# A change to a kernel

A Trainium2 kernel in raw Bass. Each change is traced through the code before it is run; then its result is given, and at the end why.

## The inputs

The reference program's inputs, by name, type and shape:

~~~text
x: float32 [32, 256, 512]
ctx_512: float32 [32, 256, 256]
L0_xattn_Wq: float32 [512, 512]
L0_xattn_bq: float32 [512]
L0_xattn_Wk: float32 [256, 512]
L0_xattn_bk: float32 [512]
L0_xattn_Wv: float32 [256, 512]
L0_xattn_bv: float32 [512]
L0_xattn_gamma: float32 [512]
L0_xattn_beta: float32 [512]
L1_xattn_Wq: float32 [512, 512]
L1_xattn_bq: float32 [512]
L1_xattn_Wk: float32 [256, 512]
L1_xattn_bk: float32 [512]
L1_xattn_Wv: float32 [256, 512]
L1_xattn_bv: float32 [512]
L1_xattn_Wo: float32 [512, 512]
L1_xattn_bo: float32 [512]
~~~

## The kernel

This version passes the check below. Parts that the changes do not touch are left out, as marked.

~~~python
from contextlib import ExitStack
import concourse.bass as bass
from concourse import mybir
F32 = mybir.dt.float32
F32R = mybir.dt.float32r
ALU = mybir.AluOpType
ACT = mybir.ActivationFunctionType
AX_X = mybir.AxisListType.X
P = 128
BANKS = 8
LOWEST = -3.4028235e38
EPS = 1e-6
FRONT = {"xT", "cT", "y", "s0", "rs", "wc", "pr"}
def tiles(name, n):
    return [(name, k) for k in range(n)]
STEADY = (tiles("xT", 4) + tiles("cT", 2) + tiles("y", 2) + tiles("nT", 4) + tiles("s0", 2)
          + tiles("y1", 2) + [("wc", 0), ("rs", 0), ("wc", 1)] + tiles("s1", 2) + tiles("pr", 2) + tiles("pt", 2)
# ... lines 18 to 26 stand in the diff
        if t[0] == "rs":
            bank[t] = (turn + 4) % BANKS
        else:
            bank[t] = turn % BANKS
            turn += 1
    bank["u0", 0], bank["rb", 0] = 5, 7
    bank.update(zip(PREP0 + PREP1A + PREP1B + PREP1C, PREP_BANKS))
    return bank
BANK = place_banks()
def front_only(order):
    return [t for t in order if t[0] in FRONT]
def insert_after(order, tile, extra):
    at = order.index(tile) + 1
    return order[:at] + extra + order[at:]
FIRST = insert_after(front_only(STEADY), ("y", 1), tiles("u0", 1) + PREP1A)
FIRST = insert_after(FIRST, ("s0", 0), tiles("rb", 1))
FIRST = insert_after(FIRST, ("s0", 1), PREP1B)
# ... lines 44 to 46 left out
BANK["late", 1], BANK["late", 2], BANK["late", 3] = 5, 0, 4
# ... lines 48 to 50 left out
LAST = insert_after(LAST, ("pt", 0), [("late", 3)]) + [("end", 0)]
BANK["end", 0] = 0
class Iteration:
# ... lines 54 to 56 left out
        self.back = j is not None or known > 0
# ... lines 58 to 70 left out
    def fill(self, tile):
        b = BANK[tile]
        def upto(order, end):
            return sum(1 for t in order[:end] if BANK[t] == b)
# ... lines 75 to 81 left out
def two_cross_attentions(nc, x, ctx, wq0, bq0, wk0, bk0, wv0, bv0, gamma, beta,
                         wq1, bq1, wk1, bk1, wv1, bv1, wo1, bo1, out):
    S, T, D = x.shape
    M, C = ctx.shape[1:]
    PAIRS = S // 2
    KD, KC = D // P, C // P
    J = 2 * T // P
    RT, RM = T // P, M // P
    SCALE = float(D) ** -0.5
    assert (T, M, D, C) == (256, 256, 512, 256) and wq0.shape == (D, D)
# ... lines 92 to 95 left out
    with ExitStack() as whole:
        def sb(name, shape, dt=F32, scope=whole):
            return scope.enter_context(nc.sbuf_tensor(name, shape, dt))
        def pair(name, shape, scope=whole):
            return sb(name + "_hi", shape, F32R, scope), sb(name + "_lo", shape, F32R, scope)
        def sem(name):
            return whole.enter_context(nc.semaphore(name))
        psum = [whole.enter_context(nc.psum_tensor(f"bank{b}", [P, 512], F32)) for b in range(BANKS)]
        ident = sb("ident", [P, P])
        ones_r = sb("ones_r", [P, P], F32R)
        terms = [sb("terms0", [P, KD + KC + 1]), sb("terms1", [P, KD + KC + 1])]
        ccol = [t[:, KD:KD + KC + 1] for t in terms]
        gamma_col, bv1_col = sb("gamma_col", [P, KD]), sb("bv1_col", [P, KD])
        gscale = sb("gscale", [P, KD])
# ... lines 110 to 112 left out
        WQK = [pair("wqk0", [P, KD, C]), pair("wqk1", [P, KD, C])]
        WV0 = pair("wv0", [P, KC, D])
        WVO = pair("wvo", [P, KC, D])
        u_b = [sb("u0_b", [P, D]), sb("u1_b", [P, D])]
        bv0_b = sb("bv0_b", [P, D])
        gamma_b = sb("gamma_b", [P, D])
        beta_b = sb("beta_b", [P, D])
        XN = [sb("x_even", [P, J, D]), sb("x_odd", [P, J, D])]
        ctxn = sb("ctxn", [P, J, C])
        with ExitStack() as between_projections:
            xprod = sb("xprod", [P, J, D], scope=between_projections)
# ... lines 124 to 126 left out
        N = sb("n", [P, J, D])
        prod = [sb("prod0", [P, D]), sb("prod1", [P, D])]
        bias2 = sb("bias2", [P, D])
# ... lines 130 to 132 left out
        CT_even, CN_even = pair("cT_even", [P, KC, J * P]), pair("cn_even", [P, J, C])
        with ExitStack() as stage0:
            wq0_sb = sb("wq0_sb", [P, KD, D], scope=stage0)
            wk0_sb = sb("wk0_sb", [P, KC, D], scope=stage0)
            wv0_sb = sb("wv0_sb", [P, KC, D], scope=stage0)
            bvwo = wq0_sb
        CT_odd, CN_odd = pair("cT_odd", [P, KC, J * P]), pair("cn_odd", [P, J, C])
        W = pair("w", [P, 2, RM, T])
        WC = pair("wc", [P, 2, KC, T])
        CT, CN = [CT_even, CT_odd], [CN_even, CN_odd]
        WQT0, WKT0 = XT, [t[:].rearrange("p a (b c) -> p (a b) c", c=C) for t in Y]
        with ExitStack() as stage1:
# ... lines 145 to 161 stand in the diff
        PC = pair("pc", [P, 2, KC, T])
        E1 = sb("e1", [P, 2, RT, M])
        R = sb("r", [P, J, D])
        r1s, negmx1, neg1, sum1, rinv1 = (sb(n, [P, J]) for n in ("r1s", "negmx1", "neg1", "sum1", "rinv1"))
        stats = sb("stats", [P, J, 6])
# ... lines 167 to 172 left out
        emptied = [sem(f"emptied{b}") for b in range(BANKS)]
        x_loaded = [sem("x_even_loaded"), sem("x_odd_loaded")]
        ctx_loaded = sem("ctx_loaded")
        last_stored = sem("last_stored")
        ROWS = 4
        rows_in_or_stored = sem("rows_in_or_stored")
# ... lines 179 to 185 stand in the diff
        betaq_products, betaq_ready = sem("betaq_products"), sem("betaq_ready")
        bq1_complete, bq1_loaded = sem("bq1_complete"), sem("bq1_loaded")
        bvwo_ready, beta_added = sem("bvwo_ready"), sem("beta_added_to_bo")
        prep_hi, first_hi = sem("prep_hi"), sem("first_weights_hi")
        hi = {n: sem(f"{n}_hi_ready") for n in ("xT", "cT", "cn", "y", "w", "wc", "nT", "y1", "pt", "pc")}
# ... lines 191 to 203 left out
        def at(tile):
            return psum[BANK[tile]]
        def wait_filled(eng, it, name, k=0):
            eng.wait_ge(filled[BANK[name, k]], it.fill((name, k)))
        def wait_emptied(eng, it, name, k=0):
            eng.wait_ge(emptied[BANK[name, k]], it.fill((name, k)))
        before_last = Iteration(PAIRS, PAIRS - 1)
        def probs0(b, mt):
            return at(("s0", b))[:, mt * T:(mt + 1) * T]
# ... lines 213 to 222 left out
        def _(sp):
            def known_early(it, value):
                if it.j is not None:
                    sp.compute_val(value)
# ... lines 227 to 229 left out
            def by_partition(v):
                return v.rearrange("(k p) -> p k", p=P)
            sp.dma_start(wq0_sb[:, 0, :], wq0[0:P, :]).then_inc(wq0_loaded[0], 16)
            for c in range(KC):
                sp.dma_start(wk0_sb[:, c, :], wk0[c * P:(c + 1) * P, :]).then_inc(wk0_loaded[c], 16)
            for k in range(1, KD):
                sp.dma_start(wq0_sb[:, k, :], wq0[k * P:(k + 1) * P, :]).then_inc(wq0_loaded[k], 16)
            for t, v in ((bq0_b, bq0), (bk0_b, bk0)):
                sp.dma_start(t[:], v.partition_broadcast(P)).then_inc(loaded["rows0"], 16)
            sp.dma_start(XN[0][:], rows_of(x_rows, 0)).then_inc(x_loaded[0], 16)
            sp.dma_start(ctxn[:], rows_of(ctx_rows, 0)).then_inc(ctx_loaded, 16)
            sp.dma_start(wv0_sb[:], wv0.rearrange("(k p) e -> p k e", p=P)).then_inc(loaded["wv0"], 16)
# ... lines 242 to 256 stand in the diff
                    sp.wait_ge(rb_loaded, spread_before)
                sp.dma_start(r0_rows.rearrange("(p j) -> p j", p=P), r0s[:]).then_inc(r0_written, 16)
            def spread_r0(written, biased):
                sp.wait_ge(r0_written, written)
                sp.wait_ge(x_biased, biased)
                sp.dma_start(RB[:], r0_rows.partition_broadcast(P)).then_inc(rb_loaded, 16)
            def iteration(it):
# ... lines 264 to 275 left out
                if it.more:
                    if it.back:
                        sp.wait_ge(n_ready, n_made)
                    sp.dma_start(XN[1 - it.parity][:], rows_of(x_rows, upcoming))\
                        .then_inc(x_loaded[1 - it.parity], 16)
                    if not it.back:
                        sp.dma_start(wo1_sb[:], wo1.rearrange("(k p) e -> p k e", p=P)).then_inc(loaded["wo1"], 16)
                    sp.wait_ge(filled[BANK["cT", KC - 1]], cT_filled)
                    sp.wait_ge(cn_lo, cn_cut)
                    sp.dma_start(ctxn[:], rows_of(ctx_rows, upcoming)).then_inc(ctx_loaded, 16)
                    write_r0(r0_made, r0_spread)
                    spread_r0(r0_in_rows, rb_free)
                if it.back and not it.before_last and not it.last:
                    for j in range(J):
                        sp.wait_ge(emptied[BANK["out", j]], out_made[j])
                    sp.dma_start(rows_of(out_rows, finished), R[:]).then_inc(rows_in_or_stored, 16)
                if it.last:
                    for j in range(J):
                        wait_emptied(sp, *((it, "late", j) if j in LATE else (before_last, "out", j)))
                    sp.dma_start(rows_of(out_rows, (PAIRS - 2) * J * P), R[:]).then_inc(rows_in_or_stored, 16)
                    for j in range(J - 1):
                        wait_emptied(sp, it, "out", j)
                        start = ((PAIRS - 1) * J + j) * P
                        sp.dma_start(out_rows[start:start + P, :], residual_of(it)[:, j, :]).then_inc(last_stored, 16)
                    start = (PAIRS * J - 1) * P
                    for tile, cols in ((("out", J - 1), slice(0, D // 2)), (("end", 0), slice(D // 2, D))):
                        wait_emptied(sp, it, *tile)
                        sp.dma_start(out_rows[start:start + P, cols], residual_of(it)[:, J - 1, cols])\
                            .then_inc(last_stored, 16)
            run(sp, iteration)
            sp.wait_ge(rows_in_or_stored, 16 * (ROWS + PAIRS - 1))
            sp.wait_ge(last_stored, 16 * (J + 1))
        @block.tensor
        def _(pe):
            def begin(it, name, k=0):
                n = it.fill((name, k))
                if it.j is not None or n > 1:
                    pe.wait_ge(emptied[BANK[name, k]], n - 1)
                return at((name, k))
            def end(mm, name, k=0):
                mm.then_inc(filled[BANK[name, k]], 1)
            def passes(w, m):
                return ((w[0], m[0]), (w[0], m[1]), (w[1], m[0]))
            def product(dst, terms, last=True, first=True):
                for n, (w, m) in enumerate(terms):
                    mm = pe.matmul(dst, w, m, start=first and n == 0, stop=last and n == len(terms) - 1)
                return mm
            def transposes(it, name, k, blocks):
                dst = begin(it, name, k)
# ... lines 325 to 338 stand in the diff
                pe.wait_ge(arrived, 16)
                for g in range(2):
                    transposes(it, name, g, [w[:, c, e * P:(e + 1) * P]
                                             for e in (2 * g, 2 * g + 1) for c in range(KC)])
            def warm_up(bank, times):
                for _ in range(times):
                    pe.matmul(psum[bank][:], ones_r[:], ones_r[:, 0:1].to_broadcast([P, 512]), start=True, stop=True)
            def prepare0(it):
# ... lines 347 to 349 left out
                def product_of_block(k):
                    wait_emptied(pe, it, "wqT0", k)
                    g, h = divmod(k, 2)
                    dst = begin(it, "wqk0", g) if h == 0 else at(("wqk0", g))
                    terms = []
                    for e in range(KD):
                        terms += passes([t[:, e, k * P:(k + 1) * P] for t in WQT0], [t[:, e, :] for t in WKT0])
                    mm = product(dst[:, h * C:(h + 1) * C], terms)
                    if h == 1:
                        end(mm, "wqk0", g)
                def first_product():
                    dst = begin(it, "wqk0", 0)[:, 0:C]
                    wq_hi, wq_lo = [t[:, :, 0:P] for t in WQT0]
                    wk_hi, wk_lo = [t[:] for t in WKT0]
                    for g in range(2):
                        pe.wait_ge(first_hi, 2 + g)
                        es = (2 * g, 2 * g + 1)
                        product(dst, [(wq_hi[:, e, :], wk_hi[:, e, :]) for e in es], first=g == 0, last=False)
                        if g == 0:
                            wait_emptied(pe, it, "wqT0", 0)
                        product(dst, [(wq_lo[:, e, :], wk_hi[:, e, :]) for e in es], first=False, last=False)
                        if g == 0:
                            wq_block(1)
                    for g in range(2):
                        wait_emptied(pe, it, "wkT0", g)
                        product(dst, [(wq_hi[:, e, :], wk_lo[:, e, :]) for e in (2 * g, 2 * g + 1)],
# ... lines 376 to 378 left out
                for c in range(KC):
                    pe.wait_ge(wk0_loaded[c], 16)
                    for e in range(KD):
                        g, h = divmod(e, 2)
                        mm = pe.transpose(at(("wkT0", g))[:, (h * KC + c) * P:(h * KC + c + 1) * P],
                                          wk0_sb[:, c, e * P:(e + 1) * P], ident[:])
                        if c == KC - 1 and h == 1:
                            end(mm, "wkT0", g)
                warm_up(BANK["wqk0", 1], 2)
# ... lines 388 to 393 left out
            def spread_u0(it):
                pe.wait_ge(u_ready, 1)
                spread(it, "u0", terms[0])
            def prepare1a(it):
                pe.wait_ge(loaded["wq1"], 16)
                for e in range(KD):
                    transposes(it, "wqT1", e, [wq1_sb[:, k, e * P:(e + 1) * P] for k in range(KD)])
                transpose_kv(it, "wkT1", wk1_sb, loaded["wk1"])
                transpose_kv(it, "wvT1", wv1_sb, loaded["wv1"])
            def prepare1b(it):
                for e in range(KD):
# ... lines 405 to 417 stand in the diff
                    if n < len(weights) - 1:
                        yield
                end(mm, "c1")
                yield
            def prepare1c(it):
                for g in range(2):
                    wait_emptied(pe, it, "wvT1", g)
# ... lines 425 to 431 stand in the diff
                for h in range(KD):
                    mm = pe.matmul(dst[:], wvT1[:, h, P:2 * P], wo1_sb[:, h, :], start=h == 0, stop=h == KD - 1)
                    if h == KD - 1:
                        end(mm, "wvo", 1)
                    small = small or column_products1(it)
# ... lines 437 to 439 left out
                dst = begin(it, "bo1")
                end(product(dst[:], [(ones_r[:].bitcast(F32), bvwo[:, 0, :])]), "bo1")
# ... lines 442 to 453 left out
            def project(it, name, source, wqk, src):
                for c in range(KC):
                    dst = begin(it, name, c)
                    for k in range(KD):
                        if c == 0:
                            wait_emptied(pe, it, source, k)
                        w = [h[:, k, c * P:(c + 1) * P] for h in wqk]
                        mm = product(dst[:], passes(w, [h[:, k, :] for h in src]),
                                     first=k == 0, last=k == KD - 1)
                    end(mm, name, c)
# ... lines 464 to 466 left out
            def scores0(it, blocks=range(2)):
                ct = CT[it.parity]
                if blocks[0] == 0:
# ... lines 470 to 472 left out
                for b in blocks:
                    dst = begin(it, "s0", b)
                    for mt in range(RM):
                        m0 = b * M + mt * P
                        part = dst[:, mt * T:(mt + 1) * T]
                        for c in range(KC):
                            if (b, mt, c) == (0, 0, 1):
                                wait_emptied(pe, it, "y", 1)
                            mm = product(part, passes([h[:, c, m0:m0 + P] for h in ct],
                                                      [h[:, c, b * T:(b + 1) * T] for h in Y]),
                                         first=c == 0, last=c == KC - 1)
                    end(mm, "s0", b)
            def scores1(it):
# ... lines 486 to 491 left out
                for b in range(2):
                    dst = begin(it, "s1", b)
                    for tt in range(RT):
                        t0 = b * T + tt * P
                        if it.last and (b, tt) == (0, 0):
                            part = dst[:, 0:M]
                            high, low = [h[:, :, t0:t0 + P] for h in Y1]
                            product(part, [(high[:, c, :], h[:, c, 0:M]) for c in range(KC) for h in ct], last=False)
                            for c in range(KC):
                                wait_emptied(pe, it, "y1", c)
                            product(part, [(low[:, c, :], ct[0][:, c, 0:M]) for c in range(KC)], first=False)
                            continue
                        terms = []
                        for c in range(KC):
                            terms += passes([h[:, c, t0:t0 + P] for h in Y1],
                                            [h[:, c, b * M:(b + 1) * M] for h in ct])
                        mm = product(dst[:, tt * M:(tt + 1) * M], terms)
                    end(mm, "s1", b)
            def weigh(it, name, b, cn, probs):
                dst = begin(it, name, b)
                for ct in range(KC):
                    terms = []
                    for mt in range(RM):
                        terms += passes([h[:, b * RM + mt, ct * P:(ct + 1) * P] for h in cn],
                                        [h[:, b, mt, :] for h in probs])
                    mm = product(dst[:, ct * T:(ct + 1) * T], terms)
                end(mm, name, b)
# ... lines 519 to 523 left out
            def row_sums(it):
                pe.wait_ge(w_lo_added, it.times(1, 1))
                dst = begin(it, "rs")
                end(product(dst[:], [(ones_r[:], W[0][:, :, mt, :]) for mt in range(RM)] + [(ones_r[:], w_lo_sum)]),
# ... lines 528 to 531 left out
            def apply(it, name, j, source, left, right):
# ... lines 533 to 536 left out
                terms = []
# ... lines 538 to 540 left out
            def late_half(it, j, ct):
                b, tt = divmod(j, RT)
                dst = begin(it, "late", j) if ct == 0 else at(("late", j))
                mm = product(dst[:], passes([h[:, b, ct, tt * P:(tt + 1) * P] for h in PC],
                                            [h[:, ct, :] for h in WVO]), first=ct == 0, last=ct == KC - 1)
                if ct == KC - 1:
                    end(mm, "late", j)
            def first_output(it):
                pe.wait_ge(hi["pc"], it.times(2, 1 - 2))
                dst = begin(it, "out", 0)
                left = [[h[:, 0, ct, 0:P] for h in PC] for ct in range(KC)]
                right = [[h[:, ct, :] for h in WVO] for ct in range(KC)]
                product(dst[:], [(l[0], r[n]) for l, r in zip(left, right) for n in range(2)], last=False)
                wait_emptied(pe, it, "pc", 0)
                end(product(dst[:], [(l[1], r[0]) for l, r in zip(left, right)], first=False), "out", 0)
            def last_output(it):
                j = J - 1
                b, tt = divmod(j, RT)
                for tile, cols in ((("out", j), slice(0, D // 2)), (("end", 0), slice(D // 2, D))):
                    dst = begin(it, *tile)
                    terms = []
                    for ct in range(KC):
                        terms += passes([h[:, b, ct, tt * P:(tt + 1) * P] for h in PC],
                                        [h[:, ct, cols] for h in WVO])
                    end(product(dst[:, cols], terms), *tile)
            def iteration(it):
                begin_it = it.j is None and it.known == 0
                if begin_it:
                    prepare0(it)
                if it.front:
                    transpose_inputs(it)
                    project(it, "y", "xT", WQK[0], XT)
                if begin_it:
# ... lines 574 to 579 left out
                if begin_it:
# ... lines 581 to 585 left out
                if begin_it:
                    prepare1b(it)
                if it.back:
                    project(it, "y1", "nT", WQK[1], NT)
# ... lines 590 to 600 left out
                if it.front:
                    if begin_it:
# ... lines 603 to 619 left out
                if begin_it:
# ... lines 621 to 633 left out
        def _(act):
            def round_bank(it, name, k, dst, bias=None):
                wait_filled(act, it, name, k)
                if bias is not None:
                    i = act.activation(dst, at((name, k))[:], ACT.Identity, bias=bias)
                else:
                    i = act.activation(dst, at((name, k))[:], ACT.Copy)
                i.then_inc(hi[name] if name in hi else prep_hi, 1)
            def copy_bank(it, name, k, dst):
                wait_filled(act, it, name, k)
                act.activation(dst, at((name, k))[:], ACT.Copy).then_inc(emptied[BANK[name, k]], 1)
# ... lines 645 to 651 stand in the diff
            def prepare0(it):
                def round_wq0(k):
                    wait_filled(act, it, "wqT0", k)
                    act.activation(WQT0[0][:, :, k * P:(k + 1) * P],
                                   at(("wqT0", k))[:].rearrange("p (e d) -> p e d", e=KD), ACT.Copy)\
                       .then_inc(first_hi, 1)
                round_wq0(0)
                for g in range(2):
                    wait_filled(act, it, "wkT0", g)
                    act.activation(two(WKT0[0], g), at(("wkT0", g))[:], ACT.Copy).then_inc(first_hi, 1)
                for k in range(1, KD):
                    round_wq0(k)
                for k in range(KD):
                    round_weights(it, 0, k, SCALE)
            def prepare1a(it):
# ... lines 667 to 673 stand in the diff
                act.wait_ge(gscale_ready, 1)
                for k in blocks:
                    round_weights(it, 1, k, gscale[:, k:k + 1])
            def cut_v0(it):
                act.wait_ge(loaded["wv0"], 16)
                act.activation(WV0[0][:], wv0_sb[:], ACT.Copy).then_inc(wv0_hi, 1)
            def beta_terms(it, blocks):
                for e in blocks:
                    act.wait_ge(betaq_products, e + 1)
                    act.activation(N[:, e, :], N[:, e, :], ACT.Copy,
                                   accum_out=betaq[:, e:e + 1]).then_inc(betaq_ready, 1)
            def bv_wo(it, blocks):
                act.wait_ge(loaded["wo1"], 16)
                act.wait_ge(loaded["cols"], 16 * 2)
                act.wait_ge(u_ready, 1)
                for h in blocks:
                    act.activation(bvwo[:, h, :], wo1_sb[:, h, :], ACT.Copy,
                                   scale=bv1_col[:, h:h + 1]).then_inc(bvwo_ready, 1)
            def finish_first(it):
# ... lines 693 to 701 left out
                copy_bank(it, "u1", 0, u_b[1][:])
# ... lines 703 to 705 left out
            def exponentials0(it):
                for b in range(2):
                    for mt in range(RM):
# ... lines 709 to 711 left out
                        e = act.activation(probs0(b, mt), E0[:, b, mt, :], ACT.Exp, scale=-1.0,
                                           bias=neg0[:, q:q + 1], accum_out=sum0[:, q:q + 1])
                    e.then_inc(exp0_ready, 1)
            def weights0(it):
                for b in range(2):
                    act.wait_ge(rinv0_ready, it.times(2, b + 1))
                    for mt in range(RM):
                        q = b * RM + mt
                        act.activation(W[0][:, b, mt, :], probs0(b, mt), ACT.Copy,
                                       scale=rinv0[:, q:q + 1]).then_inc(hi["w"], 1)
            def softmax1(it):
                for b in range(2):
                    for tt in range(RT):
                        q = b * RT + tt
                        act.wait_ge(neg1_ready, it.times(J, q + 1 - J))
                        e = act.activation(E1[:, b, tt, :], at(("s1", b))[:, tt * M:(tt + 1) * M], ACT.Exp,
                                           bias=neg1[:, q:q + 1], accum_out=sum1[:, q:q + 1])
                    e.then_inc(emptied[BANK["s1", b]], 1)
            def bias_of_rows(it, j):
                wait_emptied(act, it, "rs")
                act.activation(bias[j], bv0_b[:], ACT.Copy, scale=rs[:, j:j + 1]).then_inc(bias_ready, 1)
            def normalise_first_rows(it):
# ... lines 734 to 736 left out
                for j in range(RT):
                    act.activation(N[:, j, :], XN[it.parity][:, j, :], ACT.Identity, scale=rstd[:, j:j + 1],
                                   bias=shift[:, j:j + 1]).then_inc(n_ready, 1)
            def row_terms(it, blocks, back):
                for j in blocks:
                    act.wait_ge(prod_ready, it.times(J, j + 1 - back * J))
                    act.activation(prod[j % 2][:], prod[j % 2][:], ACT.Copy,
# ... lines 744 to 748 left out
            def next_row_terms0(it):
                for j in range(J):
                    act.wait_ge(xprod_ready, it.times(J, j + 1))
                    act.activation(xprod[:, j, :], xprod[:, j, :], ACT.Copy,
# ... lines 753 to 757 left out
            def iteration(it):
                begin_it = it.j is None and it.known == 0
                if begin_it:
                    prepare0(it)
                if it.front:
# ... lines 763 to 767 left out
                    act.activation(CN[it.parity][0][:], ctxn[:], ACT.Copy).then_inc(hi["cn"], 1)
                    if begin_it:
# ... lines 770 to 798 left out
                if it.front and not begin_it:
# ... lines 800 to 819 left out
        def _(dve):
            counted = {"prep": 0, "dots": 0}
            def low(it, name, k, dst, high, bias=None, per=0, back=0):
                dve.wait_ge(hi[name], it.times(per, k + 1 - back * per))
                src = at((name, k))[:]
# ... lines 825 to 828 left out
                i.then_inc(emptied[BANK[name, k]], 1)
            def low_weights(it, name, k, parts, bank_parts, scales):
                counted["prep"] += len(parts)
                dve.wait_ge(prep_hi, counted["prep"])
                for (high, lo), src, scale in zip(parts, bank_parts, scales):
                    i = dve.scalar_tensor_tensor(lo, src, scale, high.bitcast(F32), ALU.mult, ALU.subtract)
                i.then_inc(emptied[BANK[name, k]], 1)
            def low_wqk(it, L, scale_of, pairs_of_blocks=range(KD // 2)):
                for g in pairs_of_blocks:
                    bank = at((f"wqk{L}", g))
                    low_weights(it, f"wqk{L}", g, [[h[:, 2 * g + n, :] for h in WQK[L]] for n in range(2)],
                                [bank[:, n * C:(n + 1) * C] for n in range(2)],
                                [scale_of(2 * g + n) for n in range(2)])
            def dot(dst, a, b, scratch, part=None):
                n = counted["dots"]
                counted["dots"] += 1
                if n >= J:
                    dve.wait_ge(dots_ready, n - J + 1)
                i = dve.tensor_tensor_reduce(scratch[:, n % J if part is None else part, :], a, b, 1.0, 0.0, ALU.mult, ALU.add, dst)
                i.then_inc(dots_ready, 1)
            def dots_done():
                dve.wait_ge(dots_ready, counted["dots"])
            def wq_bk(L, wq, bk, blocks):
                for k in blocks:
                    dot(dots[L][:, k:k + 1], wq[:, k, :], bk[:], N)
            def wk_bq(L, wk, bq, bk, scratch):
                for c in range(KC):
                    dot(dots[L][:, KD + c:KD + c + 1], wk[:, c, :], bq[:], scratch)
                dot(dots[L][:, KD + KC:], bk[:], bq[:], scratch)
                dots_done()
                dve.tensor_scalar(ccol[L], dots[L][:, KD:], SCALE, None, ALU.mult).then_inc(c_ready, 1)
            def prepare0(it):
                def cut_wq0(k):
                    dve.wait_ge(first_hi, k + 3 if k else 1)
                    part = slice(k * P, (k + 1) * P)
                    dve.tensor_tensor(WQT0[1][:, :, part], at(("wqT0", k))[:].rearrange("p (e d) -> p e d", e=KD),
                                      WQT0[0][:, :, part].bitcast(F32), ALU.subtract)\
                       .then_inc(emptied[BANK["wqT0", k]], 1)
                cut_wq0(0)
                for g in range(2):
                    dve.wait_ge(first_hi, 2 + g)
                    dve.tensor_tensor(WKT0[1][:, 2 * g:2 * g + 2, :],
                                      at(("wkT0", g))[:].rearrange("p (k c) -> p k c", c=C),
                                      WKT0[0][:, 2 * g:2 * g + 2, :].bitcast(F32), ALU.subtract)\
                       .then_inc(emptied[BANK["wkT0", g]], 1)
                for k in range(1, KD):
                    cut_wq0(k)
                dve.wait_ge(loaded["rows0"], 16 * 2)
                for c in range(KC):
                    dve.wait_ge(wk0_loaded[c], 16)
                wk_bq(0, wk0_sb, bq0_b, bk0_b, N)
                low_wqk(it, 0, lambda k: SCALE)
            def row_terms0(it):
# ... lines 882 to 884 left out
                dots_done()
                dve.tensor_scalar(terms[0][:, :KD], dots[0][:, :KD], SCALE, None, ALU.mult).then_inc(u_ready, 1)
            def prepare1a(it):
                dve.wait_ge(loaded["cols"], 16 * 2)
                dve.tensor_scalar(gscale[:], gamma_col[:], SCALE, None, ALU.mult).then_inc(gscale_ready, 1)
                dve.wait_ge(rows_in_or_stored, 16 * ROWS)
                dve.tensor_tensor(bo1_b[:], bo1_b[:], beta_b[:], ALU.add).then_inc(beta_added, 1)
# ... lines 892 to 912 stand in the diff
                dve.tensor_scalar(ccol[1], at(("c1", 0))[:, 0:KC + 1], SCALE, None, ALU.mult)\
                   .then_inc(emptied[BANK["c1", 0]], 1)
            def finish_beta(it):
                dve.wait_ge(beta_added, 1)
                wait_filled(dve, it, "bo1")
                dve.tensor_tensor(beta_b[:], at(("bo1", 0))[:], bo1_b[:], ALU.add)\
                   .then_inc(emptied[BANK["bo1", 0]], 1)
            def low_wvo(it, c):
                low_weights(it, "wvo", c, [[h[:, c, :] for h in WVO]], [at(("wvo", c))[:]], [1.0])
            def first_row_terms0():
                dve.wait_ge(x_loaded[0], 16)
                wait_emptied(dve, Iteration(PAIRS, 0), "u0")
                for j in range(J):
                    if j:
                        dve.wait_ge(r0_ready, j)
                    dve.tensor_tensor_reduce(RB[:], XN[0][:, j, :], u_b[0][:], 1.0, 0.0, ALU.mult,
# ... lines 929 to 931 left out
            def maxima0(it):
                begin_it = it.j is None and it.known == 0
                row_term = RB[:].rearrange("q (j p) -> q j p" if begin_it else "q (p j) -> q j p", j=J)
                for b in range(2):
                    if b == 0:
                        if begin_it:
# ... lines 938 to 949 left out
            def maxima1(it):
                dve.wait_ge(r1s_ready, it.times(1, 0))
                for b in range(2):
                    wait_filled(dve, it, "s1", b)
                    q = slice(b * RT, (b + 1) * RT)
                    dve.tensor_reduce(negmx1[:, q], at(("s1", b))[:].rearrange("p (t m) -> p t m", t=RT), AX_X,
# ... lines 956 to 960 left out
            def normalise0(it):
# ... lines 962 to 965 left out
                for b in range(2):
                    for mt in range(RM):
# ... lines 968 to 970 left out
                        i = dve.scalar_tensor_tensor(W[1][:, b, mt, :], probs0(b, mt), rinv0[:, q:q + 1],
                                                     W[0][:, b, mt, :].bitcast(F32), ALU.mult, ALU.subtract)
                    i.then_inc(emptied[BANK["s0", b]], 1)
            def output(it, j, name="out", pair_of=None):
# ... lines 975 to 977 left out
                dve.scalar_tensor_tensor(r[:, j, :], at((name, j))[:], rinv1[:, j:j + 1], r[:, j, :],
                                         ALU.mult, ALU.add).then_inc(emptied[BANK[name, j]], 1)
            def last_output(it):
                r = residual_of(it)
                for tile, cols in ((("out", J - 1), slice(0, D // 2)), (("end", 0), slice(D // 2, D))):
                    wait_filled(dve, it, *tile)
                    dve.wait_ge(resid_ready, it.times(J, 0))
                    dve.scalar_tensor_tensor(r[:, J - 1, cols], at(tile)[:, cols], rinv1[:, J - 1:J],
                                             r[:, J - 1, cols], ALU.mult, ALU.add).then_inc(emptied[BANK[tile]], 1)
            def norm_and_output(it):
                xn = XN[it.parity]
                def add(j):
                    wait_filled(dve, it, "pr", j)
                    dve.wait_ge(x_biased, it.times(J, j + 1))
                    dve.tensor_tensor(xn[:, j, :], at(("pr", j))[:], xn[:, j, :], ALU.add)\
                       .then_inc(emptied[BANK["pr", j]], 1)
# ... lines 994 to 1002 left out
                def normalise(j):
                    dve.wait_ge(rstd_ready, it.times(2, j // RT + 1))
                    dve.tensor_scalar(N[:, j, :], xn[:, j, :], mv[:, j, 0:1], rstd[:, j:j + 1], ALU.subtract,
                                      ALU.mult).then_inc(n_ready, 1)
                def cut_pc(b):
                    low(it, "pc", b, halves(PC[1], b), halves(PC[0], b), per=2, back=1)
                def cut_pt(b):
                    low(it, "pt", b, halves(PT[1], b), halves(PT[0], b), per=2, back=1)
# ... lines 1011 to 1018 stand in the diff
                    cut_pt(1)
                    if it.last:
                        output(it, 3, "late", before_last)
                if it.front:
                    statistics(1)
# ... lines 1024 to 1035 left out
                if it.before_last:
                    add(3)
                    dve.wait_ge(rstd_ready, it.times(2, 1))
                    dve.scalar_tensor_tensor(shift[:], mv[:, 0:RT, 0], -1.0, rstd[:, 0:RT], ALU.mult,
                                             ALU.mult).then_inc(shift_ready, 1)
# ... lines 1041 to 1089 left out
            def iteration(it):
                begin_it = it.j is None and it.known == 0
                if begin_it:
                    prepare0(it)
                if it.front:
# ... lines 1095 to 1098 left out
                    if begin_it:
# ... lines 1100 to 1102 left out
                    if begin_it:
                        first_row_terms0()
                if begin_it:
# ... lines 1106 to 1109 left out
                if it.back:
                    for k in range(KD):
                        low(it, "nT", k, NT[1][:, k, :], NT[0][:, k, :], per=KD, back=1)
                if it.last:
                    output(it, 1, "late", before_last)
                if it.front:
# ... lines 1116 to 1122 stand in the diff
                    for c in range(KC):
                        low(it, "y1", c, Y1[1][:, c, :], Y1[0][:, c, :], bias=ccol[1][:, c:c + 1], per=KC, back=1)
                if it.front:
                    wait_filled(dve, it, "rs")
                    for j in range(J):
                        q = slice(j * P, (j + 1) * P)
                        i = dve.tensor_tensor_reduce(halves(E0, 0)[:, q], at(("rs", 0))[:, q], ident[:], 1.0, 0.0,
                                                     ALU.mult, ALU.add, rs[:, j:j + 1])
                    i.then_inc(emptied[BANK["rs", 0]], 1)
                    if begin_it:
# ... lines 1133 to 1140 stand in the diff
                    output(it, 2, "late", before_last)
                norm_and_output(it)
            run(dve, iteration)
        @block.gpsimd
        def _(pool):
# ... lines 1146 to 1156 left out
            def beta_products():
                pool.wait_ge(rows_in_or_stored, 16 * ROWS)
                pool.wait_ge(dots_ready, KD + KC + 1)
                for e in range(KD):
                    wait_emptied(pool, Iteration(PAIRS, 0), "wqT1", e)
                    pool.tensor_tensor(N[:, e, :], wqT1[:, e, :], beta_b[:], ALU.mult).then_inc(betaq_products, 1)
            def bv_wo_sum(half):
                pool.wait_ge(bvwo_ready, KD + 2 - half)
                pool.tensor_tensor(bvwo[:, 0:half, :], bvwo[:, 0:half, :], bvwo[:, half:2 * half, :],
                                   ALU.add).then_inc(bvwo_ready, 1)
            def rstd_of(it, b):
                pool.wait_ge(var_ready, it.times(2, b + 1))
                q = slice(b * RT, (b + 1) * RT)
                pool.tensor_tensor(rstd[:, q], var_eps[:, q], minus_half[:, q], ALU.pow).then_inc(rstd_ready, 1)
            def row_products(it, blocks, back):
                for j in blocks:
                    pool.wait_ge(n_ready, it.times(J, max(j, blocks[-1]) + 1 - back * J))
                    if j >= 2:
                        pool.wait_ge(r1_ready, it.times(J, j - 1 - back * J))
                    pool.tensor_tensor(prod[j % 2][:], N[:, j, :], u_b[1][:], ALU.mult).then_inc(prod_ready, 1)
            def next_column_products(it, blocks=range(J)):
# ... lines 1178 to 1181 left out
                for j in blocks:
                    pool.tensor_tensor(xprod[:, j, :], XN[1 - it.parity][:, j, :], u_b[0][:], ALU.mult)\
# ... lines 1184 to 1193 left out
            def scale_n(it):
# ... lines 1195 to 1197 left out
                for j in range(J):
                    pool.wait_ge(n_ready, it.times(J, j + 1 - J))
                    pool.tensor_tensor(r[:, j, :], N[:, j, :], gamma_b[:], ALU.mult).then_inc(scaled_ready, 1)
            def add_beta(it, blocks):
                r = residual_of(it)
                for j in blocks:
                    pool.wait_ge(scaled_ready, it.times(J, j + 1 - J))
                    pool.tensor_tensor(r[:, j, :], r[:, j, :], beta_b[:], ALU.add).then_inc(resid_ready, 1)
            def iteration(it):
                begin_it = it.j is None and it.known == 0
                if it.back:
                    row_products(it, range(J) if it.last else (2, 3), 1)
                if begin_it:
# ... lines 1211 to 1213 left out
                if begin_it:
# ... lines 1215 to 1217 left out
                if it.more and not begin_it:
                    next_column_products(it)
                if it.front:
                    add_w_lo(it)
                if begin_it:
                    next_column_products(it, range(J))
                if it.back:
                    add_beta(it, range(J))
# ... lines 1226 to 1240 stand in the diff
                    wait_emptied(pool, it, "bo1")
                else:
                    iteration(it)
            run(pool, guarded)
_INS = ['x', 'ctx_512', 'L0_xattn_Wq', 'L0_xattn_bq', 'L0_xattn_Wk', 'L0_xattn_bk', 'L0_xattn_Wv', 'L0_xattn_bv',
# ... lines 1246 to 1262 left out
~~~

## The check

Each version is built for the chip and then run in the instruction-level simulator with its race detector on. The run must end, and the outputs must be finite and agree with the reference within bounds. A version can fail by a data race, a semaphore race, a deadlock, NaN or inf, wrong values, a read of memory that it has not written, or a refusal by the build. The simulator fills memory that was never written with NaN and refuses most reads of bytes that still belong to an earlier tile.

## Change 1, to the kernel above

~~~diff
--- before.py
+++ after.py
@@ -18,9 +18,9 @@
           + [("pr", 2), ("pc", 0), ("pr", 3), ("pc", 1)] + tiles("out", 4))
 PREP0 = [("wqT0", 0)] + tiles("wkT0", 2) + [("wqT0", 1), ("wqT0", 2), ("wqT0", 3)] + tiles("wqk0", 2)
 PREP1A = tiles("wqT1", 4) + tiles("wkT1", 2) + tiles("wvT1", 2)
-PREP1B = tiles("wqk1", 2)
+PREP1B = tiles("wqk1", 4)
 PREP1C = [("wvo", 0), ("u1", 0), ("c1", 0), ("wvo", 1), ("bo1", 0)]
-PREP_BANKS = (7, 3, 4, 0, 1, 2, 5, 6) + (0, 1, 2, 3, 4, 5) + (2, 3, 6, 7) + (3, 1, 0, 6, 7)
+PREP_BANKS = (7, 3, 4, 0, 1, 2, 5, 6) + (0, 1, 2, 3, 4, 5) + (2, 3) + (6, 7, 2, 3) + (3, 1, 0, 6, 7)
 def place_banks():
     bank, turn = {}, 0
     for t in STEADY:
@@ -145,17 +145,16 @@
             wq1_sb = sb("wq1_sb", [P, KD, D], scope=stage1)
             wqT1 = sb("wqT1", [P, KD, D], scope=stage1)
             wk1_sb = sb("wk1_sb", [P, KC, D], scope=stage1)
-            wkT1 = sb("wkT1", [P, KD, C], scope=stage1)
+            wkT1 = sb("wkT1_bk1", [P, KD, C + 16], scope=stage1)
             wv1_sb = sb("wv1_sb", [P, KC, D], scope=stage1)
             wvT1 = sb("wvT1", [P, KD, C], scope=stage1)
             wo1_sb = sb("wo1_sb", [P, KD, D], scope=stage1)
             bo1_b = sb("bo1_b", [P, D], scope=stage1)
             bq0_b = sb("bq0_b", [P, D], scope=stage1)
             bk0_b = sb("bk0_b", [P, D], scope=stage1)
-            bk1_b = sb("bk1_b", [P, D], scope=stage1)
             betaq = sb("betaq", [P, KD], scope=stage1)
-            bq1_col, bk1_col = sb("bq1_col", [P, KD], scope=stage1), sb("bk1_col", [P, KD], scope=stage1)
-            dots = [sb(f"dots{n}", [P, KD + KC + 1], scope=stage1) for n in range(2)]
+            bq1_col = sb("bq1_col", [P, KD], scope=stage1)
+            dots = [sb("dots0", [P, KD + KC + 1], scope=stage1)]
         NT = pair("nT", [P, KD, J * P])
         Y1 = pair("y1", [P, KC, J * P])
         PT = pair("pt", [P, 2, RM, T])
@@ -179,7 +178,7 @@
         wq0_loaded = [sem(f"wq0_block{k}_loaded") for k in range(KD)]
         wk0_loaded = [sem(f"wk0_block{c}_loaded") for c in range(KC)]
         loaded = {n: sem(f"{n}_loaded") for n in
-                  ("wv0", "rows0", "rows1", "cols", "wq1", "wk1", "wv1", "wo1")}
+                  ("wv0", "rows0", "bk1", "cols", "wq1", "wk1", "wv1", "wo1")}
         ident_ready, consts_ready, zeroed = sem("ident_ready"), sem("consts_ready"), sem("zeroed")
         wv0_hi, wv0_ready, gscale_ready = sem("wv0_rounded"), sem("wv0_ready"), sem("gscale_ready")
         dots_ready, u_ready, c_ready = sem("dots_ready"), sem("u_ready"), sem("c_ready")
@@ -242,15 +241,14 @@
             for t, v in ((bv0_b, bv0), (gamma_b, gamma), (beta_b, beta), (bo1_b, bo1)):
                 sp.dma_start(t[:], v.partition_broadcast(P)).then_inc(rows_in_or_stored, 16)
             sp.dma_start(wq1_sb[:], wq1.rearrange("(k p) e -> p k e", p=P)).then_inc(loaded["wq1"], 16)
-            sp.dma_start(bk1_b[:], bk1.partition_broadcast(P)).then_inc(loaded["rows1"], 16)
             with nc.allow_non_contiguous_dma("two vectors, one element per partition"):
                 for t, v in ((gamma_col, gamma), (bv1_col, bv1)):
                     sp.dma_start(t[:], by_partition(v)).then_inc(loaded["cols"], 16)
             sp.dma_start(wk1_sb[:], wk1.rearrange("(k p) e -> p k e", p=P)).then_inc(loaded["wk1"], 16)
             sp.dma_start(wv1_sb[:], wv1.rearrange("(k p) e -> p k e", p=P)).then_inc(loaded["wv1"], 16)
             with nc.allow_non_contiguous_dma("two vectors, one element per partition"):
-                for t, v in ((bq1_col, bq1), (bk1_col, bk1)):
-                    sp.dma_start(t[:], by_partition(v)).then_inc(bq1_loaded, 16)
+                sp.dma_start(wkT1[:, :, C], by_partition(bk1)).then_inc(loaded["bk1"], 16)
+                sp.dma_start(bq1_col[:], by_partition(bq1)).then_inc(bq1_loaded, 16)
             def write_r0(ready, spread_before):
                 sp.wait_ge(r0s_ready, ready)
                 if spread_before is not None:
@@ -325,14 +323,10 @@
                 for n, src in enumerate(blocks):
                     mm = pe.transpose(dst[:, n * P:(n + 1) * P], src, ident[:])
                 end(mm, name, k)
-            def weight_product(it, L, wqT, wkT, k):
-                g, h = divmod(k, 2)
-                dst = begin(it, f"wqk{L}", g) if h == 0 else at((f"wqk{L}", g))
-                for e in range(KD):
-                    mm = pe.matmul(dst[:, h * C:(h + 1) * C], wqT[:, e, k * P:(k + 1) * P], wkT[:, e, :],
-                                   start=e == 0, stop=e == KD - 1)
-                if h == 1:
-                    end(mm, f"wqk{L}", g)
+            def weight_product(it, k):
+                dst = begin(it, "wqk1", k)
+                end(product(dst[:, 0:C + 1], [(wqT1[:, e, k * P:(k + 1) * P], wkT1[:, e, 0:C + 1]) for e in range(KD)]),
+                    "wqk1", k)
             def spread(it, name, columns):
                 transposes(it, name, 0, [columns[:, k:k + 1].to_broadcast([P, P]) for k in range(KD)])
             def transpose_kv(it, name, w, arrived):
@@ -405,13 +399,14 @@
                     wait_emptied(pe, it, "wqT1", e)
                 for g in range(2):
                     wait_emptied(pe, it, "wkT1", g)
+                pe.wait_ge(loaded["bk1"], 16)
                 for k in range(KD):
-                    weight_product(it, 1, wqT1, wkT1, k)
+                    weight_product(it, k)
             def column_products1(it):
                 pe.wait_ge(bq1_complete, 1)
                 dst = begin(it, "c1")
                 weights = [wkT1[:, e, c * P:(c + 1) * P] for c in range(KC) for e in range(KD)]
-                weights += [bk1_col[:, e:e + 1].to_broadcast([P, P]) for e in range(KD)]
+                weights += [wkT1[:, e, C:C + 1].to_broadcast([P, P]) for e in range(KD)]
                 for n, w in enumerate(weights):
                     c, e = divmod(n, KD)
                     mm = pe.matmul(dst[:, c:c + 1], w, betaq[:, e:e + 1], start=e == 0, stop=e == KD - 1)
@@ -425,7 +420,7 @@
                 pe.wait_ge(loaded["wo1"], 16)
                 dst = begin(it, "wvo", 0)
                 end(product(dst[:], [(wvT1[:, h, 0:P], wo1_sb[:, h, :]) for h in range(KD)]), "wvo", 0)
-                pe.wait_ge(u_ready, 2)
+                pe.wait_ge(u_ready, 1 + KD)
                 spread(it, "u1", terms[1])
                 dst = begin(it, "wvo", 1)
                 small = None
@@ -645,7 +640,7 @@
             def two(t, g):
                 return t[:, 2 * g:2 * g + 2, :].rearrange("p k c -> p (k c)")
             def round_weights(it, L, k, scale):
-                g, h = divmod(k, 2)
+                g, h = divmod(k, 2) if L == 0 else (k, 0)
                 wait_filled(act, it, f"wqk{L}", g)
                 act.activation(WQK[L][0][:, k, :], at((f"wqk{L}", g))[:, h * C:(h + 1) * C], ACT.Copy,
                                scale=scale).then_inc(prep_hi, 1)
@@ -667,7 +662,9 @@
                 for e in range(KD):
                     copy_bank(it, "wqT1", e, wqT1[:, e, :])
                 for g in range(2):
-                    copy_bank(it, "wkT1", g, two(wkT1, g))
+                    wait_filled(act, it, "wkT1", g)
+                    act.activation(wkT1[:, 2 * g:2 * g + 2, 0:C], at(("wkT1", g))[:].rearrange("p (k c) -> p k c", c=C),
+                                   ACT.Copy).then_inc(emptied[BANK["wkT1", g]], 1)
                 for g in range(2):
                     copy_bank(it, "wvT1", g, two(wvT1, g))
             def prepare1b(it, blocks):
@@ -892,21 +889,15 @@
             def cut_v0(it):
                 dve.wait_ge(wv0_hi, 1)
                 dve.tensor_tensor(WV0[1][:], wv0_sb[:], WV0[0][:].bitcast(F32), ALU.subtract).then_inc(wv0_ready, 1)
-            def row_terms1(it, blocks):
-                dve.wait_ge(loaded["wq1"], 16)
-                dve.wait_ge(loaded["rows1"], 16)
-                for k in blocks:
-                    dot(dots[1][:, k:k + 1], wq1_sb[:, k, :], bk1_b[:], (wk0_sb, wv0_sb)[k // 2], k % 2)
-                if blocks[-1] < KD - 1:
-                    return
-                dots_done()
-                dve.wait_ge(gscale_ready, 1)
-                dve.tensor_tensor(terms[1][:, :KD], dots[1][:, :KD], gscale[:], ALU.mult).then_inc(u_ready, 1)
             def prepare1b(it, g):
-                low_wqk(it, 1, lambda k: gscale[:, k:k + 1], (g,))
+                for k in (2 * g, 2 * g + 1):
+                    bank, scale = at(("wqk1", k)), gscale[:, k:k + 1]
+                    wait_filled(dve, it, "wqk1", k)
+                    dve.tensor_scalar(terms[1][:, k:k + 1], bank[:, C:C + 1], scale, None, ALU.mult).then_inc(u_ready, 1)
+                    low_weights(it, "wqk1", k, [[h[:, k, :] for h in WQK[1]]], [bank[:, 0:C]], [scale])
             def complete_bq1():
                 dve.wait_ge(betaq_ready, KD)
-                dve.wait_ge(bq1_loaded, 16 * 2)
+                dve.wait_ge(bq1_loaded, 16)
                 dve.tensor_tensor(betaq[:], bq1_col[:], betaq[:], ALU.add).then_inc(bq1_complete, 1)
             def column_terms1(it):
                 wait_filled(dve, it, "c1")
@@ -1011,8 +1002,6 @@
                 if it.front:
                     add(0)
                     statistics(0)
-                    if not it.back:
-                        row_terms1(it, (3,))
                     add(1)
                 if it.back:
                     cut_pt(0)
@@ -1116,7 +1105,6 @@
                     maxima0(it)
                     normalise0(it)
                 if begin_it:
-                    row_terms1(it, (0,))
                     prepare1b(it, 0)
                     low(it, "wc", 0, halves(WC[1], 0), halves(WC[0], 0), per=2)
                 if it.back:
@@ -1133,8 +1121,6 @@
                         prepare1b(it, 1)
                     for b in range(1 if begin_it else 0, 2):
                         low(it, "wc", b, halves(WC[1], b), halves(WC[0], b), per=2)
-                if begin_it:
-                    row_terms1(it, (1, 2))
                 if it.back:
                     maxima1(it)
                 if it.last:
@@ -1226,15 +1212,17 @@
                 if it.front:
                     add_bias(it)
                 if it.front:
+                    rstd_of(it, 0)
                     if begin_it:
                         bv_wo_sum(2)
-                    rstd_of(it, 0)
-                    if begin_it:
-                        bv_wo_sum(1)
+                        rstd_of(it, 1)
                         wait_emptied(pool, it, "u1")
                     if not it.before_last:
                         row_products(it, (0, 1), 0)
-                    rstd_of(it, 1)
+                    if begin_it:
+                        bv_wo_sum(1)
+                    else:
+                        rstd_of(it, 1)
             def guarded(it):
                 if it.j is None and it.known == 0:
                     iteration(it)
~~~

### Trace

1. The hunks in order.
 - Tile table: `PREP1B = tiles("wqk1", 4)`, and `PREP_BANKS` gains banks 2 and 3.
 - stage1 buffers: wkT1 becomes [P, 4, 272]; bk1_b, bk1_col and the second dots are dropped.
 - Semaphores: "rows1" becomes "bk1".
 - SP: bk1 goes by DMA to `wkT1[:, :, C]`; bq1_loaded receives one DMA.
 - PE: `weight_product` makes one bank per block, 257 columns wide. `prepare1b` waits on bk1, `column_products1` takes column C, and u1 waits `u_ready` at 1 + KD.
 - ACT: `round_weights` indexes by k for L=1; the wkT1 copy skips the padding.
 - DVE: row_terms1 is gone. `prepare1b` reads column C into terms[1]. bq1_loaded is awaited at 16.
 - Pool: `rstd_of`, `bv_wo_sum` and `row_products` are reordered in the first iteration.

2. Bank table. PREP0 8 + PREP1A 8 + PREP1B 4 + PREP1C 5 = 25 tiles. The tuple has 8 + 6 + 2 + 4 + 5 = 25 entries. So wvT1 stays on 2 and 3, wqk1 takes 6, 7, 2, 3, and wvo, u1, c1, wvo, bo1 take 3, 1, 0, 6, 7 as before. `fill` counts from the order lists, so the totals follow by themselves.

3. Can PE block for ever at wqk1 blocks 2 and 3? `begin` waits for the previous tile of bank 2, which is wvT1 0. ACT empties it by `copy_bank(it, "wvT1", g, two(wvT1, g))`, in the same prepare1a that empties wkT1, and PE already waits for wkT1. The transposes of wvT1 are issued in PE's prepare1a, before prepare1b. No later PE work is needed. Blocks 0 and 1 use banks 6 and 7 as the old pair did.

4. The next tile on bank 3 is wvo 0, which now needs wqk1 3 emptied. DVE does that in `prepare1b(it, 1)`, after its rs loop and before low of wc 1. In the old code PE's u1 wait needed `row_terms1(it, (3,))`, which stood after add(0). So the old prepare1c had to follow pr 0 on PE, hence rs and wc too. The new dependency is met earlier than the old one. On bank 2, pr 3 waits for wqk1 2, emptied by the same DVE call.

5. Matmul shapes. `dst[:, 0:C + 1]` is 257 fp32, or 1028 bytes, inside a 2 KiB bank. The Trainium skill limits one matmul output to a bank of 512 fp32. Both operands are plain F32 in SBUF. `product` starts at n == 0 and stops at e = 3; one group owns the bank, so no bits are cleared under another.

6. Who writes column C before PE reads it? The SP line `sp.dma_start(wkT1[:, :, C], by_partition(bk1)).then_inc(loaded["bk1"], 16)` does, and PE runs `pe.wait_ge(loaded["bk1"], 16)` before block 0. Element [p, e, C] holds bk1[e·128 + p], the same contraction index as wkT1[p, e, :]. ACT writes columns 0:C only, disjoint from the DMA. Columns 257 to 271 are never read. `column_products1` runs later on PE, after that wait.

7. Values. Column C of block k is the sum over e of wq1[row, e]·bk1[e], which is the old dot. It is scaled by gscale column k into `terms[1][:, k:k + 1]`. That is the old product with gscale, in fp32.

8. Counts. `prep_hi`: wqk0 brings DVE's count to 4; the new calls wait for 5, 6, 7, 8 in block order, while ACT increments once per k. The unseen ACT call sites are unchanged, and the old code rounded the same four blocks. `u_ready`: 1 from row_terms0, then 4, so 5 = 1 + KD. Other printed waits ask for 1. `dots_ready`: wk_bq gives 3 and row_terms0 gives 4, so Pool's `KD + KC + 1` = 7 is still reached. bq1_loaded receives 16, as awaited.

9. Scope overlay. wkT1 grows 256 bytes and bk1_b leaves, so buffers behind wkT1 shift against those that reuse stage1 space. wkT1 now ends 256 bytes into PT, wvT1 reaches into PC, wo1_sb into E1, bq0_b into R, and betaq moves down within R.
 - PT, PC and E1 are written in back halves, after PE has filled pt, pc or s1, hence after PE's preparation reads. ACT's own reads of wo1_sb precede its E1 writes, and bo1_b is read by DVE before the neg1_ready increments that ACT awaits.
 - bq0_b and bk0_b are read by DVE at the start. Pool reaches R only past `wait_emptied(pool, it, "bo1")`.
 The total shrinks.

10. Do DVE and ACT meet in one bank? DVE does `wait_filled(dve, it, "wqk1", k)` and reads `bank[:, C:C + 1]`; ACT's `round_weights` waits for the same fill and reads columns 0:C. Between them no printed wait stands; the prep_hi wait comes afterwards, in low_weights. The Trainium skill says ScalarE and VectorE reads of one bank and quadrant at one time collide on silicon. This is a genuine hazard unless ACT's rounding is already ordered before DVE's earlier normalise0 waits; the ACT call sites are left out. Both accesses are reads, the bytes are disjoint, and no value depends on their order. A detector of conflicting data accesses has nothing to report; one that counts read pairs per bank would report it. This stays open.

11. Pool order. `rstd_of(it, 1)` now stands before bv_wo_sum(1), so PE's bo1 depends on DVE's aggregate(1), and so on pr 2 and pr 3. If PE issued bo1 ahead of pr 3 this would be a cycle. PE's placement is left out. `bv_wo_sum(1)` also waits behind u1 and n_ready 2. u1 needs ACT's copy and terms[1], neither depending on bo1 on the printed lines. rstd_of(1) itself needs only var_ready. No cycle shows on the printed lines.

12. DVE legality and neighbours. tensor_scalar has one PSUM input and an SBUF pointer scalar, with fp32 output to SBUF. The STT takes one PSUM and one SBUF tensor. The `emptied` increment sits on the STT, behind the column read on the same in-order engine. ACT's new wkT1 copy has matching [P, 2, 256] shapes.

13. Weighing. Arithmetic, counts, initial writes and overlay all close. Two places remain possible: the ACT and DVE reads of one wqk1 bank (B), and the Pool order against unseen PE lines (D). Neither is certain on the printed lines, and the read pair ranks first. The riskiest new access that closes is PE's read of wkT1 column C, closed by `pe.wait_ge(loaded["bk1"], 16)`. The forecast is a pass, with moderate confidence.

Verdict before the run: it passes the check (chance of passing: 62 in 100).

### Result

The version failed with a data race.

~~~text
PsumBankConflict: PSUM bank conflict (core 0): DVE READ(bank6) and the earlier Activation READ(bank6) both use PSUM bank 6, partitions 0-31, and nothing orders them: the earlier instruction is Activation instruction #39 and engine DVE is only synchronized with Activation instructions through #38.
Prior Instruction I-1804 : ACT Activation wait:S[filled6]>=3 out=[dt.float32r@wqk1_hi_set:[[1024, 128], [1, 256]]] in=[dt.float32@bank6_set:[[512, 128], [1, 256]], 0, dt.float32@gscale_set:[[4, 128], [1, 1]], 0] func=ActivationFunctionType.Copy  update:S[prep_hi]++1
Current Instruction I-2323 : DVE TensorScalarPtr wait:S[filled6]>=3 out=[dt.float32@terms1_set:[[7, 128], [1, 1]]] in=[dt.float32@bank6_set+256:[[512, 128], [1, 1]], dt.float32@gscale_set:[[4, 128], [1, 1]]] op0=AluOpType.mult reverse0=False op1=AluOpType.bypass reverse1=False apply_transpose=False is_tensor_scalar_addr=False is_scalar_tensor_tensor=False is_tensor_tensor_scan=False negate_second_output=False  update:S[u_ready]++1
~~~

## Trying a fix

Step 10 found it: ACT's `round_weights` (instruction #39) and DVE's read of column 256 both wait only for filled6 at 3. The repair must put ACT's prep_hi increment before each `terms[1]` read, for all four blocks, while keeping that read ahead of `emptied`.

~~~diff
--- before.py
+++ after.py
@@ -893,5 +893,5 @@
                 for k in (2 * g, 2 * g + 1):
                     bank, scale = at(("wqk1", k)), gscale[:, k:k + 1]
-                    wait_filled(dve, it, "wqk1", k)
+                    dve.wait_ge(prep_hi, counted["prep"] + 1)
                     dve.tensor_scalar(terms[1][:, k:k + 1], bank[:, C:C + 1], scale, None, ALU.mult).then_inc(u_ready, 1)
                     low_weights(it, "wqk1", k, [[h[:, k, :] for h in WQK[1]]], [bank[:, 0:C]], [scale])
~~~

The new waits ask for 5, 6, 7, 8, the values that `low_weights` awaits next, so no count or dependency is added. ACT's increment follows its bank read, its fill wait and its `gscale_ready` wait, so all three orders carry over to DVE. Buffer sizes stay. The open risk is a fault hidden behind the first: the Pool order around `bv_wo_sum(1)` against unseen PE lines, or the shifted stage1 overlay. A pass is more likely. Chance of passing: 80 in 100.

The patched version passed the check.

The run confirms that the new wait orders the two reads for all four blocks; the patched version was not run on a chip. That `prep_hi` at 5 to 8 marks the rounding of blocks 0 to 3 in turn rests on ACT's call sites, which are left out; the passing run bears it out. The try's "no count or dependency is added" is right about the counts and about what the next `low_weights` awaits, but the patch does add one dependency: each `terms[1]` read, and with it its `u_ready` increment, now follows ACT's rounding of that block. The patch cures the fault. It gives up the freedom of DVE's one-column read to run beside ACT's rounding of the same block, which is the collision itself. The other concerns in the forecast, the Pool order and the stage1 overlay, drew no report from the check.

## Why change 1 failed

The deciding rule, in the message and the Trainium skill's page on PSUM alike, is that two engines may not use one bank and quadrant unordered, reads against reads included; disjoint columns do not help. Before the change, DVE read the `wqk1` tiles only inside `low_weights`, behind its wait on `prep_hi`.

A chip would be harmed where the reads overlap in time: that page gives `PSUM_COLLISION`, status 1004, with mostly wrong data for a ScalarE read against a VectorE read.

The trace in hindsight. Step 10 found the exact pair and that "no printed wait stands" between the accesses, then left it open: "A detector of conflicting data accesses has nothing to report". It assumed that a read pair with no dependence on order could go unreported, though the rule it had just cited covers reads against reads and the step itself granted that a detector "that counts read pairs per bank would report it". Step 13 then ranked the pair first and still forecast a pass. The printed code also showed the protection: `low_weights` first waits on a count that ACT raises, `dve.wait_ge(prep_hi, counted["prep"])`, and the old `prepare1b` touched the bank only through it.

Step 8's values 5 to 8 hold, but in the failing version they guard only the later read. Step 11's Pool order is unchanged in the patched version, which passed; the simulator reported no deadlock there.

To carry over. When an engine gains a new read of a PSUM bank, look for semaphore waits that order it, before or after, against every other engine's access to that bank and quadrant, reads included; a shared "filled" semaphore orders both readers after PE but not against each other.
